# A change to a kernel

A Trainium2 kernel in raw Bass. Each change is traced through the code before it is run; then its result is given, and at the end why.

## The inputs

From the reference program:

~~~python
kernel_name = 'mk_recurrent_d1_jaxref_r8_b316b1'
~~~

The reference program's inputs, by name, type and shape:

~~~text
L0_attn_u: float32 [4, 256, 256]
L0_attn_W_in: float32 [1156, 256]
L0_attn_W_conv: float32 [640, 1, 4]
L0_attn_b_conv: float32 [640]
L0_attn_dt_bias: float32 [4]
L0_attn_A_log: float32 [4]
L0_attn_D: float32 [4]
L0_attn_norm_w: float32 [512]
L0_attn_W_out: float32 [256, 512]
L0_ffn_wg: float32 [256, 8]
L0_ffn_fc1_w: float32 [8, 256, 1024]
L0_ffn_fc1_b: float32 [8, 1024]
L0_ffn_fc2_w: float32 [8, 1024, 256]
L0_ffn_fc2_b: float32 [8, 256]
~~~

## The kernel

This version passes the check below. Parts that the changes do not touch are left out, as marked.

~~~python
from contextlib import ExitStack
import concourse.bass as bass
from concourse import mybir
F32 = mybir.dt.float32
BF16 = mybir.dt.bfloat16
I32 = mybir.dt.int32
U32 = mybir.dt.uint32
F16 = mybir.dt.float16
ALU = mybir.AluOpType
ACT = mybir.ActivationFunctionType
AX_X = mybir.AxisListType.X
P = 128
TAPS = 4
EPS = 1e-5
XN_SCALE = 1024.0
GATE_SCALE = 4096.0
TINY = 2.0 ** -43
EXP1 = float(1 << 23)
DROPPED = float(1 << 20)
def layer(nc, x, w_in_t, w_small, head_params, channel_params, w_out_t,
          fc1_w, fc1_b, fc2_w, fc2_b, out):
    TOKENS, DM = x.shape
    KD = DM // P
    TILES = TOKENS // P
    HEADS = head_params.shape[1] // 3
    DI = w_out_t.shape[0]
    HT = DI // P
    STATE = (w_in_t.shape[1] - 2 * DI - HEADS) // 2
    EXPERTS, _, HIDDEN = fc1_w.shape
    FT = HIDDEN // P
    CHOICES = 2
    Q = CHOICES * TILES
    CAP = CHOICES * TOKENS // EXPERTS
    CH = CAP // P
    PARTS = 2
    SPAN = 512
    SPANS = TOKENS // SPAN
    SEQ = 256
    SEQS = TOKENS // SEQ
    NSMALL = HEADS + EXPERTS
    CTILES = HT + 1
    NX = CTILES * SPANS
    EARLY = CTILES
    NCONV = 7
    assert HT == HEADS and STATE == 64 and CH == 2 and KD == 2
    xn_dram = nc.dram_tensor("xn_rows", [TOKENS, PARTS * DM], F16).ap()
    moe_dram = nc.dram_tensor("moe_rows", [TOKENS, DM], F32).ap()
    decay_dram = nc.dram_tensor("decay_rows", [TILES * HEADS, P], F32).ap()
    with ExitStack() as ctx:
        def sb(name, shape, dt=F32):
            return ctx.enter_context(nc.sbuf_tensor(name, shape, dt))
        def sem(name):
            return ctx.enter_context(nc.semaphore(name))
        bank = [ctx.enter_context(nc.psum_tensor(f"bank{i}", [P, 512], F32)) for i in range(8)]
# ... lines 55 to 57 left out
        win = sb("win", [P, KD, w_in_t.shape[1]])
# ... lines 59 to 62 left out
        wout = sb("wout", [P, HT, DM])
# ... lines 64 to 71 left out
        ones = sb("ones", [P, P])
# ... lines 73 to 108 left out
        gsum = sb("gsum", [P, SEQ])
        rms = sb("rms", [P, 3, TILES])
# ... lines 111 to 124 left out
        to_half = sb("to_half", [P, EXPERTS])
        fc1_back = sb("fc1_back", [P, EXPERTS])
        eo = sb("eo", [P, 2, CH, DM])
        nothing = sb("nothing", [P, 2])
        zeros = eo[:, :, :, :].rearrange("p u h c -> p (u h c)")
        xn = hid[:, 0, :, :].rearrange("p f s -> p (f s)").rearrange("p (t c) -> p t c", c=DM)
        onehot = hid[:, 1, :, :].rearrange("p f s -> p (f s)").bitcast(F16).rearrange("p (q s) -> p q s", q=Q)
        x_tok = xn_t[:, :, :].rearrange("p k t -> p (k t)")[:, 0:2 * HT * P].rearrange(
            "p (c h l) -> p c h l", c=2, h=HT)
        s_out = win[:, :, :].rearrange("p k c -> p (k c)")[:, 0:TILES * (DM + 1)].rearrange(
            "p (t c) -> p t c", t=TILES)
        was_xh = xh[:, :, :, :].rearrange("p t a c -> p (t a c)").bitcast(F32)
        g = was_xh[:, 0:HT * SEQ].rearrange("p (h l) -> p h l", h=HT)
        gsq = was_xh[:, HT * SEQ:2 * HT * SEQ].rearrange("p (h l) -> p h l", h=HT)
        g_last = w1s[:, 0, 0, :, :].rearrange("p k f -> p (k f)").bitcast(F32).rearrange("p (h l) -> p h l", h=HT)
        gs = [g] * (SEQS - 1) + [g_last]
        def rows_of(a):
            return a.rearrange("p k f -> p (k f)").rearrange("p (t c) -> p t c", c=DM)
        moe, x_again, moe_s = rows_of(w1[:, 0, :, :]), rows_of(w1[:, 1, :, :]), w2[:, 0, :, :]
        x_loaded = [sem(f"x_loaded{i}") for i in range(2)]
# ... lines 145 to 159 left out
        dve_steps = sem("dve_steps")
# ... lines 161 to 216 left out
        mix_ready = sem("mix_ready")
        xt_psum = sem("xt_psum")
        xt_ready = sem("xt_ready")
        y_psum = sem("y_psum")
        y_read = sem("y_read")
        g_ready = sem("g_ready")
        gsq_ready = sem("gsq_ready")
        gsum_half = sem("gsum_half")
        b1_read = sem("b1_read")
        gsum_ready = sem("gsum_ready")
        s_psum = sem("s_psum")
        s_ready = sem("s_ready")
        x_reloaded = sem("x_reloaded")
        moe_loaded = [sem(f"moe_loaded{i}") for i in range(4)]
        moe_silu = sem("moe_silu")
        product_ready = sem("product_ready")
        out_ready = sem("out_ready")
        stored = sem("stored")
        x_v = x.rearrange("(t p) d -> p t d", p=P)
        xn_v = xn_dram.rearrange("(t p) d -> p t d", p=P)
        out_v = out.rearrange("(t p) d -> p t d", p=P)
        moe_v = moe_dram.rearrange("(t p) d -> p t d", p=P)
        win_v = w_in_t.rearrange("(k p) c -> p k c", p=P)
        w1_v = fc1_w.rearrange("e (k p) f -> e p k f", p=P)
        w2_v = fc2_w.rearrange("e (f p) d -> e p f d", p=P)
        decay_v = decay_dram.rearrange("(b r) l -> b (r l)", b=SEQS)
        HALF = TILES // 2
        E = EXPERTS
        dt_bias = heads[:, 0:HEADS]
        a_log = heads[:, HEADS:2 * HEADS]
        def d_skip(h):
            return heads[:, 2 * HEADS + h:2 * HEADS + h + 1]
        def tap(c, j):
            return taps[:, c * TAPS + j:c * TAPS + j + 1]
        def conv_bias(c):
            return chan[:, CTILES * TAPS + c:CTILES * TAPS + c + 1]
        def norm_w(h):
            return chan[:, CTILES * TAPS + CTILES + h:CTILES * TAPS + CTILES + h + 1]
        Z = [(m, n) for n in range(SPANS) for m in range(HT)]
        X = [(m, n) for n in range(SPANS) for m in [HT] + list(range(HT))]
        Z_BANK = [5, 6, 7, 4, 0, 1, 4, 0]
        X_BANK = [5, 6, 7]
        PROJ = ([("z", j) for j in range(6)] + [("x", 0), ("x", 1), ("x", 2), ("z", 6), ("z", 7)]
                + [("x", j) for j in range(3, NX)])
        WARM_UP = 14
        TRANSPOSED, FC1_BANKS, CB_BANK, Y_BANKS = 0, [1, 2, 3, 4], 5, [6, 7]
        S_BANKS = [Y_BANKS, Y_BANKS, [3, 4], Y_BANKS]
        NB1 = len(FC1_BANKS)
        FIRST_SUMS = bank[3][:, TILES * NSMALL:TILES * NSMALL + 2]
        B1_TOTALS = bank[3][:, TILES * NSMALL + 2:TILES * NSMALL + 2 + EXPERTS]
        TURNED = bank[3][0:TILES * HEADS, P:2 * P]
        TABLE = bank[2][:, P:P + CH * 4 * EXPERTS].rearrange("p (h j e) -> p h j e", h=CH, j=4)
        PRODUCTS = [(0, 0), (0, 1), (1, 0)]
        def proj_index(kind, j):
            return PROJ.index((kind, j)) + 1
        block = ctx.enter_context(nc.Block())
        @block.sync
        def _(sp):
            def load_w1(e):
                sp.dma_start(w1[:, e % 2, :, :], w1_v[e:e + 1].rearrange("e p k f -> (e p) k f")
                             ).then_inc(w1_loaded[e % 2], 16)
            def load_w2(e):
                sp.dma_start(w2[:, e % 3, :, :], w2_v[e:e + 1].rearrange("e p f d -> (e p) f d")
                             ).then_inc(w2_loaded[e % 3], 16)
                sp.dma_start(b2[:, e % 3, :], fc2_b[e:e + 1].to_broadcast([P, DM])).then_inc(b2_loaded[e % 3], 16)
            def load_decays(b):
                sp.dma_start(decays[:, :, :].rearrange("p h l -> p (h l)"),
                             decay_v[b:b + 1].to_broadcast([P, 2 * HEADS * P])).then_inc(decays_loaded, 16)
            for i in range(2):
                half = slice(i * HALF, (i + 1) * HALF)
                sp.dma_start(x_sb[:, half, :], x_v[:, half, :]).then_inc(x_loaded[i], 16)
            for n in range(2):
                c = slice(n * DI, DI if n == 0 else w_in_t.shape[1])
                sp.dma_start(win[:, :, c], win_v[:, :, c]).then_inc(win_loaded[n], 16)
            load_w1(0)
            load_w1(1)
            sp.wait_ge(zeros_ready, 1)
            for i in range(TOKENS // (4 * P)):
                dst = moe_dram[i * 4 * P:(i + 1) * 4 * P, :].rearrange("(p r) c -> p (r c)", p=P)
                sp.dma_start(dst, zeros).then_inc(moe_cleared, 16)
            load_w2(0)
            for i in range(2):
                half = slice(i * HALF, (i + 1) * HALF)
                sp.wait_ge(xn_split, (i + 1) * HALF)
                sp.dma_start(xn_v[:, half, :], xh[:, half, :, :].rearrange("p t a c -> p t (a c)")
                             ).then_inc(xn_stored, 16)
            load_w2(1)
            sp.dma_start(wout[:, :, :], w_out_t.rearrange("(h p) d -> p h d", p=P)).then_inc(wout_loaded, 16)
            load_w2(2)
            sp.wait_ge(w1_split, 1)
            load_w1(2)
            sp.wait_ge(decay_t_ready, 1)
            sp.dma_start(decay_dram, decay_t[:, :]).then_inc(decay_stored, 16)
            sp.wait_ge(decay_stored, 16)
            load_decays(0)
            sp.wait_ge(w1_split, 2)
            load_w1(3)
            for e in range(E):
                if e + 4 < E:
                    sp.wait_ge(w1_split, e + 3)
                    load_w1(e + 4)
                if e % 2 == 0 and e // 2 + 1 < SEQS:
                    sp.wait_ge(mix_scanned, 2 * HEADS * (e // 2 + 1))
                    load_decays(e // 2 + 1)
                if e == E - 3:
                    sp.wait_ge(w1_split, E)
                    sp.dma_start(x_again, x_v).then_inc(x_reloaded, 16)
                if e + 3 < E:
                    sp.wait_ge(fc2_psum, CH * (e + 1))
                    sp.wait_ge(eo_biased, CH * (e + 1))
                    load_w2(e + 3)
            for u in range(2):
                for h in range(CH):
                    sp.wait_ge(rows_scattered[u][h], 16 * E // 2)
            for i in range(4):
                t = slice(2 * i, 2 * i + 2)
                sp.dma_start(moe[:, t, :], moe_v[:, t, :]).then_inc(moe_loaded[i], 16)
            for i in range(4):
                t = slice(2 * i, 2 * i + 2)
                sp.wait_ge(out_ready, i + 1)
                sp.dma_start(out_v[:, t, :], moe[:, t, :]).then_inc(stored, 16)
            sp.wait_ge(stored, 64)
        @block.gpsimd
        def _(pool):
            G = nc.gpsimd
            G.memset(zeros, 0.0).then_inc(zeros_ready, 1)
            G.memset(ident_row[:, :], 0.0).then_inc(blanks_ready, 1)
            G.memset(ident16[:, :], 0.0).then_inc(blanks_ready, 1)
            G.memset(before16[:, :], 1.0).then_inc(blanks_ready, 1)
            pool.wait_ge(blanks_ready, 3)
            G.affine_select(out=ident[:, :], in_=ident[:, :], compare_op=ALU.not_equal, fill=1.0,
                            base=0, pattern=[[-1, P]], channel_multiplier=1).then_inc(masks_ready, 1)
            G.iota(prefer[:, :], pattern=[[-1, EXPERTS]], base=EXPERTS, channel_multiplier=0,
                   allow_small_or_imprecise_dtypes=True).then_inc(masks_ready, 1)
            G.affine_select(out=ident16[:, :], in_=ident16[:, :], compare_op=ALU.not_equal, fill=1.0,
                            base=0, pattern=[[-1, P]], channel_multiplier=1).then_inc(masks_ready, 1)
            G.affine_select(out=before16[:, :], in_=before16[:, :], compare_op=ALU.is_gt, fill=0.0,
                            base=0, pattern=[[1, P]], channel_multiplier=-1).then_inc(masks_ready, 1)
            G.memset(ones16[:, :], 1.0).then_inc(masks_ready, 1)
            G.memset(ones[:, :], 1.0).then_inc(masks_ready, 1)
            G.iota(slot_no[:, :], pattern=[[1, CAP]], base=0, channel_multiplier=0,
                   allow_small_or_imprecise_dtypes=True).then_inc(masks_ready, 1)
            G.iota(token_no[:, :], pattern=[[P, TILES]], base=1, channel_multiplier=1,
                   allow_small_or_imprecise_dtypes=True).then_inc(masks_ready, 1)
            G.memset(nothing[:, :], 0.0).then_inc(masks_ready, 1)
            for t in range(TILES):
                pool.wait_ge(xn_ready[t % 2], t // 2 + 1)
                G.tensor_copy(xh[:, t, 0, :], xn[:, t, :]).then_inc(xn_high, 1)
                pool.wait_ge(xn_high, t + 1)
                G.tensor_tensor(xh[:, t, 1, :], xn[:, t, :], xh[:, t, 0, :], ALU.subtract).then_inc(xn_split, 1)
                if t == 3:
                    pool.wait_ge(chan_loaded, 16)
                    G.tensor_scalar(taps[:, :], chan[:, 0:CTILES * TAPS], 1.0 / XN_SCALE, None, ALU.mult
                                    ).then_inc(taps_ready, 1)
                    pool.wait_ge(b1_loaded, 16)
                    G.tensor_tensor(b1_sq[:, :, :], b1[:, :, :], b1[:, :, :], ALU.mult).then_inc(b1_squared, 1)
            pool.wait_ge(decay_ready, 1)
            G.memset(decay[0:1, :, :, 0], 0.0).then_inc(decay_cut, 1)
            def gather(e):
                if e >= 2:
                    pool.wait_ge(slots_t_psum, e - 1)
                for h in range(CH):
                    G.indirect_dma_start(
                        out=slots[:, e % 2, h, :], out_offset=None, in_=xn_dram,
                        in_offset=bass.IndirectOffsetOnAxis(ap=gather_i[:, h, e:e + 1].bitcast(U32), axis=0),
                        bounds_check=TOKENS - 1, oob_is_err=False).then_inc(slots_loaded[e % 2], 16)
            pool.wait_ge(gathers_known, 1)
            pool.wait_ge(xn_stored, 32)
            gather(0)
            gather(1)
            gather(2)
            gather(3)
            pool.wait_ge(moe_cleared, 16 * TOKENS // (4 * P))
            pool.wait_ge(rows_known, 1)
            def scatter(e):
                u = e % 2
                for h in range(CH):
                    if e >= 1:
                        pool.wait_ge(rows_scattered[1 - u][h], 16 * ((e - 1) // 2 + 1))
                for h in range(CH):
                    pool.wait_ge(eo_ready, e * CH + h + 1)
                    G.indirect_dma_start(
                        out=moe_dram,
                        out_offset=bass.IndirectOffsetOnAxis(ap=row_i[:, h, e:e + 1].bitcast(U32), axis=0),
                        in_=eo[:, u, h, :], in_offset=None, bounds_check=TOKENS - 1,
                        oob_is_err=False, compute_op=ALU.add).then_inc(rows_scattered[u][h], 16)
            for e in range(E):
                if e + 4 < E:
                    gather(e + 4)
                scatter(e)
        @block.scalar
        def _(act):
            A = nc.scalar
            act.dma_start(wsmall[:, :, :], w_small.rearrange("(k p) c -> p k c", p=P)).then_inc(wsmall_loaded, 16)
            act.dma_start(heads[:, :], head_params[0:1, :].to_broadcast([P, 3 * HEADS])).then_inc(heads_loaded, 16)
            act.dma_start(chan[:, :], channel_params).then_inc(chan_loaded, 16)
            act.dma_start(b1[:, :, :], fc1_b).then_inc(b1_loaded, 16)
            def transposed(t):
                act.wait_ge(xn_t_psum, t + 1)
                A.copy(xn_t[:, :, t * P:(t + 1) * P],
                       bank[t % 2][:, 0:KD * P].rearrange("p (k c) -> p k c", k=KD)).then_inc(xn_t_ready, 1)
# ... lines 418 to 427 left out
            def square_w1(e):
                act.wait_ge(w1_loaded[e % 2], 16 * (e // 2 + 1))
                junk = w1s[:, e % 2, 0, :, :].rearrange("p k f -> p (k f)")
                A.activation(junk, w1[:, e % 2, :, :].rearrange("p k f -> p (k f)"), ACT.Square,
                             accum_out=squares[:, e:e + 1]).then_inc(w1_squared, 1)
            def high_w1(e):
                act.wait_ge(scales_ready, max(e, 1))
                act.wait_ge(w1_squared, e + 1)
                A.activation(w1s[:, e % 2, 0, :, :].rearrange("p k f -> p (k f)"),
                             w1[:, e % 2, :, :].rearrange("p k f -> p (k f)"), ACT.Copy,
                             scale=to_half[:, e:e + 1]).then_inc(w1_high, 1)
# ... lines 439 to 446 left out
            def silu_z(j):
                m, n = Z[j]
                act.wait_ge(proj_psum, proj_index("z", j))
                A.activation(zs[:, m, n * SPAN:(n + 1) * SPAN], bank[Z_BANK[j]][:, :], ACT.Silu,
                             scale=1.0 / XN_SCALE).then_inc(z_ready, 1)
# ... lines 452 to 459 left out
            def conv_silu(j):
                m, n = X[j]
                act.wait_ge(conv_ready, j + 1)
                dst = bc[:, n * SPAN:(n + 1) * SPAN] if m == HT else xc[:, m, n * SPAN:(n + 1) * SPAN]
                A.activation(dst, conv[:, j % NCONV, :], ACT.Silu, bias=conv_bias(m)).then_inc(conv_read, 1)
                if m == HT:
                    act.wait_ge(conv_read, j + 1)
# ... lines 467 to 485 left out
            for h in range(HT):
                A.activation(wout[:, h, :], wout[:, h, :], ACT.Copy, scale=norm_w(h)).then_inc(wout_scaled, 1)
            A.activation(nothing[:, 1:2], nothing[:, 0:1], ACT.Gelu)
            def gelus(e):
# ... lines 490 to 496 left out
            def copy_x(b):
                if b == 0:
                    act.wait_ge(proj_psum, len(PROJ))
                else:
                    act.wait_ge(y_psum, 2 * b)
                for c in range(2):
                    act.wait_ge(xt_psum, 2 * b + c + 1)
                    for h in range(HT):
                        A.activation(x_tok[:, c, h, :], bank[Y_BANKS[c]][:, h * P:(h + 1) * P], ACT.Copy,
                                     scale=dt_sb[:, 2 * b + c, h:h + 1]).then_inc(xt_ready, 1)
            def bias_rows(e):
                u = e % 2
                act.wait_ge(b2_loaded[e % 3], 16 * (e // 3 + 1))
                for h in range(CH):
                    if e >= 2:
                        act.wait_ge(rows_scattered[u][h], 16 * (e // 2))
                    A.activation(eo[:, u, h, :], b2[:, e % 3, :], ACT.Copy, scale=slot_gate[:, h, e:e + 1]
                                 ).then_inc(eo_biased, 1)
            def square_g(b):
                if b:
                    act.wait_ge(gsum_ready, b)
                for i in range(2):
                    act.wait_ge(g_ready, 2 * b + i + 1)
                    A.square(gsq[:, 2 * i:2 * i + 2, :], gs[b][:, 2 * i:2 * i + 2, :]).then_inc(gsq_ready, 1)
            def copy_s(b, chunks=(0, 1)):
                for c in chunks:
                    act.wait_ge(s_psum, 2 * b + c + 1)
                    A.copy(s_out[:, 2 * b + c, :], bank[S_BANKS[b][c]][:, 0:DM + 1]).then_inc(s_ready, 1)
            def silu_moe(i):
                t = slice(2 * i, 2 * i + 2)
                act.wait_ge(moe_loaded[i], 16)
                A.activation(moe_s[:, t, :], moe[:, t, :], ACT.Silu).then_inc(moe_silu, 1)
            gelus(0)
            square_w1(2)
            first_tap(6)
            first_tap(7)
            act.wait_ge(moe_cleared, 16 * TOKENS // (4 * P))
# ... lines 534 to 551 left out
                if e + 3 < E:
                    square_w1(e + 3)
                if e + 1 < E:
                    bias_rows(e + 1)
                if e % 2 == 1 and e < E - 1:
                    square_g(e // 2)
            copy_x(SEQS - 1)
            A.activation(nothing[:, 1:2], nothing[:, 0:1], ACT.Silu)
            square_g(SEQS - 1)
            copy_s(SEQS - 2)
            silu_moe(0)
            silu_moe(1)
            copy_s(SEQS - 1, (0,))
            silu_moe(2)
            silu_moe(3)
            copy_s(SEQS - 1, (1,))
        @block.vector
        def _(dve):
            V = nc.vector
            chained = [0]
            def step(ins):
                chained[0] += 1
                ins.then_inc(dve_steps, 1)
            def link(ins):
                step(ins)
                dve.wait_ge(dve_steps, chained[0])
            def stats(i):
                dve.wait_ge(x_loaded[i], 16)
                for t in range(i * HALF, (i + 1) * HALF):
                    step(V.bn_stats(bn[:, t, :], x_sb[:, t, :]))
                dve.wait_ge(dve_steps, chained[0])
                for t in range(i * HALF, (i + 1) * HALF):
                    step(V.bn_aggr(mv[:, t, :], bn[:, t, :]))
                dve.wait_ge(dve_steps, chained[0])
                half = slice(i * HALF, (i + 1) * HALF)
                V.tensor_scalar(stat[:, 9, half], mv[:, half, 1], EPS, None, ALU.add).then_inc(var_ready, 1)
            def normalise(i):
                half = slice(i * HALF, (i + 1) * HALF)
# ... lines 590 to 602 left out
            def over_e(a):
                return a.unsqueeze(2).to_broadcast([P, a.shape[1], EXPERTS])
# ... lines 605 to 615 left out
            def r(ins):
                r_count[0] += 1
                ins.then_inc(router_steps, 1)
            def d(ins):
                d_count[0] += 1
                ins.then_inc(dt_steps, 1)
            def after_r():
                dve.wait_ge(router_steps, r_count[0])
            def after_d():
                dve.wait_ge(dt_steps, d_count[0])
# ... lines 626 to 713 left out
            def power(to, exponents, slope, at_zero):
                return V.tensor_scalar(to.bitcast(I32), exponents.bitcast(I32), slope * EXP1,
                                       float(127 + at_zero) * EXP1, ALU.mult, ALU.add)
# ... lines 717 to 728 left out
            def scales(e):
                one = slice(e, e + 1)
                dve.wait_ge(sums_psum, e)
                V.tensor_scalar(sums[:, one], bank[TRANSPOSED][:, 0:1], b1_total[:, one], TINY, ALU.add, ALU.max
                                ).then_inc(sums_read, 1)
                dve.wait_ge(sums_read, e)
                link(V.tensor_scalar(exps[:, one].bitcast(U32), sums[:, one].bitcast(U32), 24, None,
                                     ALU.logical_shift_right))
                step(power(to_half[:, one], exps[:, one], -1.0, 77))
                link(power(fc1_back[:, one], exps[:, one], 1.0, -77 - 10))
                dve.sem_inc(scales_ready, 1)
            def low_w1(e):
                dve.wait_ge(w1_high, e + 1)
                V.scalar_tensor_tensor(w1s[:, e % 2, 1, :, :].rearrange("p k f -> p (k f)"),
                                       w1[:, e % 2, :, :].rearrange("p k f -> p (k f)"), to_half[:, e:e + 1],
                                       w1s[:, e % 2, 0, :, :].rearrange("p k f -> p (k f)"),
                                       ALU.mult, ALU.subtract).then_inc(w1_split, 1)
            def convolve(js):
                for d in range(1, TAPS):
                    for j in js:
                        m, n = X[j]
                        src = bank[X_BANK[j % 3]][:, :].rearrange("p (b l) -> p b l", l=SEQ)
                        acc = conv[:, j % NCONV, :].rearrange("p (b l) -> p b l", l=SEQ)
                        if d == 1:
                            dve.wait_ge(tap_ready, j + 1)
                        else:
                            dve.wait_ge(conv_steps, 2 * js[0] + (d - 2) * len(js) + js.index(j) + 1)
                        V.scalar_tensor_tensor(acc[:, :, d:], src[:, :, 0:SEQ - d], tap(m, TAPS - 1 - d),
                                               acc[:, :, d:], ALU.mult, ALU.add
                                               ).then_inc(conv_steps if d < TAPS - 1 else conv_ready, 1)
            after_r()
            V.tensor_tensor(hotpay[:, :, :, :], hot[:, :, :].unsqueeze(2).to_broadcast([P, Q, 4, EXPERTS]),
# ... lines 761 to 781 left out
            def turn_slots(e):
                dve.wait_ge(slots_t_psum, e + 1)
                V.tensor_copy(slots_t[:, e % 2, :, :, :].rearrange("p a k s -> p (a k s)"),
                              bank[TRANSPOSED][:, :].bitcast(F16)).then_inc(slots_t_ready, 1)
            def scan_mix(b):
                dve.wait_ge(decays_loaded, 16 * (b + 1))
                if b:
                    dve.wait_ge(y_psum, 2 * b)
                for h in range(HEADS):
                    V.tensor_tensor_scan(mix0[:, h, :], decays[:, h, :], ident_row[:, :], 0.0, ALU.mult, ALU.add
                                         ).then_inc(mix_scanned, 1)
                    V.tensor_tensor_scan(mix1[:, h, :], decays[:, h, P:SEQ], ident_row[:, 0:P], 0.0,
                                         ALU.mult, ALU.add).then_inc(mix_scanned, 1)
            def finish_mix(b):
                dve.wait_ge(cb_psum, b + 1)
                dve.wait_ge(mix_scanned, 2 * HEADS * (b + 1))
                V.tensor_tensor(mix0[:, :, :], mix0[:, :, :],
                                bank[CB_BANK][:, 0:SEQ].unsqueeze(1).to_broadcast([P, HEADS, SEQ]), ALU.mult
                                ).then_inc(mix_ready, 1)
                V.tensor_tensor(mix1[:, :, :], mix1[:, :, :],
                                bank[CB_BANK][:, SEQ:SEQ + P].unsqueeze(1).to_broadcast([P, HEADS, P]), ALU.mult
                                ).then_inc(mix_ready, 1)
            def gated(b):
                now = slice(b * SEQ, (b + 1) * SEQ)
                g = gs[b]
                if 0 < b < SEQS - 1:
                    dve.wait_ge(s_psum, 2 * b)
                for i in range(2):
                    dve.wait_ge(y_psum, 2 * b + i + 1)
                    for h in (2 * i, 2 * i + 1):
                        V.scalar_tensor_tensor(g[:, h, :], xc[:, h, now], d_skip(h),
                                               bank[Y_BANKS[i]][:, (h % 2) * SEQ:(h % 2 + 1) * SEQ],
                                               ALU.mult, ALU.add).then_inc(y_read, 1)
                    two = slice(2 * i, 2 * i + 2)
                    dve.wait_ge(y_read, b * HT + 2 * i + 2)
                    V.tensor_tensor(g[:, two, :], g[:, two, :], zs[:, two, now], ALU.mult).then_inc(g_ready, 1)
            def sum_heads(b):
                dve.wait_ge(gsq_ready, 2 * b + 2)
                V.tensor_tensor(gsq[:, 0:2, :], gsq[:, 0:2, :], gsq[:, 2:4, :], ALU.add).then_inc(gsum_half, 1)
                dve.wait_ge(gsum_half, b + 1)
                if b:
                    dve.wait_ge(s_psum, 2 * b)
                V.tensor_tensor(gsum[:, :], gsq[:, 0, :], gsq[:, 1, :], ALU.add).then_inc(gsum_ready, 1)
            def expert_rows(e):
                u = e % 2
                dve.wait_ge(eo_biased, CH * (e + 1))
                dve.wait_ge(dve_steps, chained[0])
                for h in range(CH):
                    dve.wait_ge(fc2_psum, e * CH + h + 1)
                    V.scalar_tensor_tensor(eo[:, u, h, :], bank[FC1_BANKS[h]][:, 0:DM], slot_gate[:, h, e:e + 1],
                                           eo[:, u, h, :], ALU.mult, ALU.add).then_inc(eo_ready, 1)
            def normalise_rows(first, end):
                dve.wait_ge(s_ready, end)
                ms, y_, t_ = (rms[:, k, first:end] for k in range(3))
                link(V.tensor_scalar(ms, s_out[:, first:end, DM], 1.0 / DI, EPS, ALU.mult, ALU.add))
                link(V.tensor_scalar(y_.bitcast(U32), ms.bitcast(U32), 1, None, ALU.logical_shift_right))
                link(V.tensor_scalar(y_.bitcast(I32), y_.bitcast(I32), -1.0, float(0x5F3759DF), ALU.mult, ALU.add))
                for _ in range(3):
                    link(V.tensor_tensor(t_, y_, y_, ALU.mult))
                    link(V.scalar_tensor_tensor(t_, t_, -0.5, ms, ALU.mult, ALU.mult))
                    link(V.scalar_tensor_tensor(y_, t_, 1.5, y_, ALU.add, ALU.mult))
                for t in range(first, end):
                    step(V.tensor_scalar(s_out[:, t, 0:DM], s_out[:, t, 0:DM], rms[:, 1, t:t + 1], None, ALU.mult))
            turn_slots(0)
            convolve([3])
            link(V.tensor_scalar(row_t[:, :, :], table[:, :, 0, :], 0.0, DROPPED, ALU.is_equal, ALU.mult))
            V.scalar_tensor_tensor(row_i[:, :, :], table[:, :, 0, :], -1.0, row_t[:, :, :], ALU.add, ALU.add
                                   ).then_inc(rows_known, 1)
            link(V.tensor_tensor(slot_gate[:, :, :], table[:, :, 1, :], table[:, :, 2, :], ALU.add))
            link(V.tensor_tensor(slot_gate[:, :, :], slot_gate[:, :, :], table[:, :, 3, :], ALU.add))
            V.tensor_scalar(slot_gate[:, :, :], slot_gate[:, :, :], 1.0 / GATE_SCALE, None, ALU.mult
                            ).then_inc(gates_known, 1)
# ... lines 854 to 858 left out
            dve.wait_ge(gates_known, 1)
            for e in range(E):
                b = e // 2
                if e % 2 == 1 and e < E - 1:
                    finish_mix(b)
                if e + 2 < E:
                    scales(e + 2)
                if e % 2 == 1 and e < E - 1:
                    gated(b)
                if e == 0:
                    convolve([8, 9])
                    scan_mix(0)
                if e + 2 < E:
                    low_w1(e + 2)
                    turn_slots(e + 2)
                if e == E - 2:
                    scan_mix(b)
                if e == E - 1:
                    finish_mix(b)
                if e % 2 == 1 and e < E - 1:
                    sum_heads(b)
                expert_rows(e)
                if e % 2 == 1 and b + 2 < SEQS:
                    scan_mix(b + 1)
            normalise_rows(0, 4)
            gated(SEQS - 1)
            sum_heads(SEQS - 1)
            normalise_rows(4, 6)
            def multiply(i):
                t = slice(2 * i, 2 * i + 2)
                dve.wait_ge(moe_silu, i + 1)
                V.tensor_tensor(moe[:, t, :], s_out[:, t, 0:DM], moe_s[:, t, :], ALU.mult).then_inc(product_ready, 1)
            def add_x(i):
                t = slice(2 * i, 2 * i + 2)
                dve.wait_ge(product_ready, i + 1)
                V.tensor_tensor(moe[:, t, :], moe[:, t, :], x_again[:, t, :], ALU.add).then_inc(out_ready, 1)
            dve.wait_ge(dve_steps, chained[0])
            dve.wait_ge(x_reloaded, 16)
            for i in range(3):
                multiply(i)
                add_x(i)
            normalise_rows(6, 8)
            dve.wait_ge(dve_steps, chained[0])
            multiply(3)
            add_x(3)
        @block.tensor
        def _(pe):
            T = nc.tensor
            pe.wait_ge(zeros_ready, 1)
            for _ in range(WARM_UP):
                T.matmul(bank[7][:, 0:P], zeros[:, 0:P], zeros[:, 0:P], start=True, stop=True)
            pe.wait_ge(masks_ready, 1)
            def small_products(t):
                pe.wait_ge(xn_t_ready, t + 1)
                for k in range(KD):
                    last = T.matmul(bank[3][:, t * NSMALL:(t + 1) * NSMALL], xn_t[:, k, t * P:(t + 1) * P],
                                    wsmall[:, k, :], start=(k == 0), stop=(k == KD - 1))
                return last
            def transposes(i):
                for t in range(i * HALF, (i + 1) * HALF):
                    pe.wait_ge(xn_ready[t % 2], t // 2 + 1)
                    if t >= 2:
                        pe.wait_ge(xn_t_ready, t - 1)
                    for k in range(KD):
                        last = T.transpose(bank[t % 2][:, k * P:(k + 1) * P], xn[:, t, k * P:(k + 1) * P], ident[:, :])
                    last.then_inc(xn_t_psum, 1)
                    if t == 2:
                        pe.wait_ge(wsmall_loaded, 16)
                    if t >= i * HALF + 2:
                        small_products(t - 2)
                small_products((i + 1) * HALF - 2)
                return small_products((i + 1) * HALF - 1)
            Z_BEFORE = {4: ("t", 8), 5: ("t", 8), 6: ("z", 3), 7: ("z", 4)}
            def project(kind, j):
                m, n = (Z if kind == "z" else X)[j]
                pe.wait_ge(win_loaded[0 if kind == "z" else 1], 16)
                pe.wait_ge(xn_t_ready, (n + 1) * HALF)
                if kind == "z" and j in Z_BEFORE:
                    what, count = Z_BEFORE[j]
                    pe.wait_ge(xn_t_ready if what == "t" else z_ready, count if what == "t" else count + 1)
                if kind == "x":
                    if j < 3:
                        pe.wait_ge(z_ready, j + 1)
                    else:
                        pe.wait_ge(conv_ready, j - 2)
                c = m * P if kind == "z" else DI + m * P
                dst = bank[Z_BANK[j] if kind == "z" else X_BANK[j % 3]]
                for k in range(KD):
                    last = T.matmul(dst[:, :], win[:, k, c:c + P], xn_t[:, k, n * SPAN:(n + 1) * SPAN],
                                    start=(k == 0), stop=(k == KD - 1))
                last.then_inc(proj_psum, 1)
            def place_products():
                pe.wait_ge(hot_ready, 1)
                T.matmul(bank[2][:, 0:Q * EXPERTS], before16[:, :], hot[:, :, :].rearrange("p q e -> p (q e)"),
                         start=True, stop=False)
                for n in range(Q - 1):
                    dst = bank[2][:, (n + 1) * EXPERTS:Q * EXPERTS].rearrange("p (q e) -> p q e", e=EXPERTS)
                    last = T.matmul(dst, ones16[:, :],
                                    hot[:, n, :].unsqueeze(1).to_broadcast([P, Q - 1 - n, EXPERTS]),
                                    start=False, stop=(n == Q - 2))
                last.then_inc(place_psum, 1)
            def table_products():
                pe.wait_ge(hotpay_ready, 1)
# ... lines 962 to 969 left out
            def first_squares():
                pe.wait_ge(exp_in_ready, 2)
                pe.wait_ge(w1_squared, 2)
                pe.wait_ge(b1_summed, 1)
                T.matmul(FIRST_SUMS, ones[:, :], squares[:, 0:2], start=True, stop=True)
                T.matmul(B1_TOTALS, ones[:, :], b1_sum[:, :], start=True, stop=True).then_inc(sums_psum, 1)
            def weight_squares(e):
                pe.wait_ge(w1_squared, e + 1)
                T.matmul(bank[TRANSPOSED][:, 0:1], ones[:, :], squares[:, e:e + 1], start=True, stop=True
                         ).then_inc(sums_psum, 1)
            def turn_decays():
                pe.wait_ge(decay_cut, 1)
                pe.wait_ge(sums_read, 1)
                T.transpose(TURNED, decay[:, :, :, :].rearrange("p b h c -> p (b h c)"), ident[:, :]).then_inc(decay_psum, 1)
            def turn_slots(e):
                pe.wait_ge(slots_loaded[e % 2], 32 * (e // 2 + 1))
                if e == 0:
                    pe.wait_ge(masks_ready, 3)
                    pe.wait_ge(z_ready, 8)
                else:
                    pe.wait_ge(slots_t_ready, e)
                    if e >= 2:
                        pe.wait_ge(sums_read, e)
                dst = bank[TRANSPOSED][:, :].bitcast(F16)
                for h in range(CH):
                    for k in range(PARTS * KD):
                        last = T.transpose(dst[:, k * CAP + h * P:k * CAP + (h + 1) * P],
                                           slots[:, e % 2, h, k * P:(k + 1) * P], ident16[:, :])
                last.then_inc(slots_t_psum, 1)
            def fc1(e, tiles):
                pe.wait_ge(slots_t_ready, e + 1)
                pe.wait_ge(w1_split, e + 1)
                for f in tiles:
                    if f >= NB1:
                        pe.wait_ge(hid_ready, e * FT + f - NB1 + 1)
                    elif e >= 2 and f < CH:
                        pe.wait_ge(eo_ready, (e - 2) * CH + f + 1)
                    elif e:
                        pe.wait_ge(hid_ready, (e - 1) * FT + f + NB1 + 1)
                    dst = bank[FC1_BANKS[f % NB1]][:, 0:CAP]
                    for k in range(KD):
                        for a, b in PRODUCTS:
                            last = T.matmul(dst, w1s[:, e % 2, a, k, f * P:(f + 1) * P], slots_t[:, e % 2, b, k, :],
                                            start=(k == 0 and (a, b) == PRODUCTS[0]),
                                            stop=(k == KD - 1 and (a, b) == PRODUCTS[-1]))
                    last.then_inc(fc1_psum, 1)
            def fc2(e, h):
                pe.wait_ge(w2_loaded[e % 3], 16 * (e // 3 + 1))
# ... lines 1018 to 1023 left out
                for f in range(FT):
                    last = T.matmul(dst, hid[:, e % 2, f, rows], w2[:, e % 3, f, :], start=(f == 0), stop=(f == FT - 1))
                last.then_inc(fc2_psum, 1)
            def channels(b):
                now, later = slice(b * SEQ, (b + 1) * SEQ), slice(b * SEQ + P, (b + 1) * SEQ)
                n = b * SEQ // SPAN
                pe.wait_ge(c_moved[n], 16)
                pe.wait_ge(conv_read, (n + 1) * CTILES)
                if b == 0:
                    pe.wait_ge(conv_ready, NX)
                else:
                    pe.wait_ge(mix_ready, 2 * b)
                T.matmul(bank[CB_BANK][:, 0:SEQ], bc[0:STATE, b * SEQ:b * SEQ + P], c_low[:, now],
                         start=True, stop=True)
                T.matmul(bank[CB_BANK][:, SEQ:SEQ + P], bc[0:STATE, later], c_low[:, later],
                         start=True, stop=True).then_inc(cb_psum, 1)
                for c in range(2):
                    if b == SEQS - 1:
                        pe.wait_ge(y_read, HT * b)
                    elif b:
                        pe.wait_ge(s_ready, 2 * (b - 1) + c + 1)
                    for h in range(HT):
                        last = T.transpose(bank[Y_BANKS[c]][:, h * P:(h + 1) * P],
                                           xc[:, h, b * SEQ + c * P:b * SEQ + (c + 1) * P], ident[:, :])
                    last.then_inc(xt_psum, 1)
            def mixed(b):
                pe.wait_ge(xt_ready, 2 * HT * (b + 1))
                pe.wait_ge(mix_ready, 2 * b + 2)
                for h in range(HEADS):
                    dst = bank[Y_BANKS[h // 2]][:, (h % 2) * SEQ:(h % 2 + 1) * SEQ]
                    T.matmul(dst, x_tok[:, 0, h, :], mix0[:, h, :], start=True, stop=False)
                    last = T.matmul(dst[:, P:SEQ], x_tok[:, 1, h, :], mix1[:, h, :], start=False, stop=True)
                    if h % 2:
                        last.then_inc(y_psum, 1)
            def out_proj(b):
                pe.wait_ge(wout_scaled, HT)
                pe.wait_ge(g_ready, 2 * b + 2)
                for c in range(2):
                    tokens = slice(c * P, (c + 1) * P)
                    dst = bank[S_BANKS[b][c]]
                    for h in range(HT):
                        T.matmul(dst[:, 0:DM], gs[b][:, h, tokens], wout[:, h, :],
                                 start=(h == 0), stop=(h == HT - 1))
                    pe.wait_ge(gsum_ready, b + 1)
                    T.matmul(dst[:, DM:DM + 1], gsum[:, tokens], ones[:, 0:1],
                             start=True, stop=True).then_inc(s_psum, 1)
            transposes(0)
            project("z", 0)
            project("z", 1)
            transposes(1).then_inc(small_psum, 1)
            for j in (2, 3, 4):
                project("z", j)
            pe.wait_ge(masks_ready, 6)
            place_products()
            first_squares()
# ... lines 1079 to 1091 left out
            fc1(0, range(FT))
            turn_slots(1)
            project("x", 6)
            project("x", 7)
            for e in range(E):
                if e + 1 < E:
                    fc1(e + 1, range(CH))
                    if e + 2 < E:
                        weight_squares(e + 2)
                    fc1(e + 1, range(CH, FT))
                if e == 0:
                    for j in (8, 9):
                        project("x", j)
                if e % 2 == 1 and e < E - 1:
                    mixed(e // 2)
                if e + 2 < E:
                    turn_slots(e + 2)
                for h in range(CH):
                    fc2(e, h)
                if e % 2 == 0:
                    channels(e // 2)
                elif e < E - 3:
                    out_proj(e // 2)
            mixed(SEQS - 1)
            out_proj(SEQS - 2)
            out_proj(SEQS - 1)
def kernel(**inputs):
    import numpy as np
    import concourse.bacc as bacc
    from concourse.bass_utils import run_bass_kernel_spmd
    a = {k.split("_", 2)[2]: np.asarray(v) for k, v in inputs.items()}
    di, heads, taps = a["W_out"].shape[1], a["A_log"].shape[0], a["W_conv"].shape[2]
    w_in_t = np.ascontiguousarray(a["W_in"].T)
    small0 = w_in_t.shape[1] - heads
    ctiles = a["W_conv"].shape[0] // P
    channels = np.concatenate([
        a["W_conv"].reshape(ctiles, P, taps).transpose(1, 0, 2).reshape(P, ctiles * taps),
        a["b_conv"].reshape(ctiles, P).T, a["norm_w"].reshape(di // P, P).T], axis=1)
    e, hidden = a["fc1_b"].shape
    arrays = {
        "x": a["u"].reshape(-1, a["u"].shape[-1]),
        "w_in_t": w_in_t,
        "w_small": np.concatenate([w_in_t[:, small0:], a["wg"]], axis=1),
        "head_params": np.concatenate([a["dt_bias"], a["A_log"], a["D"]])[None],
        "channel_params": channels,
        "w_out_t": a["W_out"].T,
        "fc1_w": a["fc1_w"],
        "fc1_b": a["fc1_b"].reshape(e, hidden // P, P).transpose(2, 0, 1),
        "fc2_w": a["fc2_w"],
        "fc2_b": a["fc2_b"],
    }
    arrays = {k: np.ascontiguousarray(v) for k, v in arrays.items()}
    nc = bacc.Bacc("TRN2", target_bir_lowering=False, num_devices=1)
    args = [nc.dram_tensor(k, v.shape, mybir.dt.from_np(v.dtype), kind="ExternalInput").ap() for k, v in arrays.items()]
    args.append(nc.dram_tensor("out", arrays["x"].shape, F32, kind="ExternalOutput").ap())
    layer(nc, *args)
    r = run_bass_kernel_spmd(nc, [arrays], core_ids=[0])
    return r.results[0]["out"].reshape(a["u"].shape)
~~~

## The check

Each version is built for the chip and then run in the instruction-level simulator with its race detector on. The run must end, and the outputs must be finite and agree with the reference within bounds. A version can fail by a data race, a semaphore race, a deadlock, NaN or inf, wrong values, a read of memory that it has not written, or a refusal by the build. The simulator fills memory that was never written with NaN and refuses most reads of bytes that still belong to an earlier tile.

## Change 1, to the kernel above

~~~diff
--- before.py
+++ after.py
@@ -131,8 +131,7 @@
         onehot = hid[:, 1, :, :].rearrange("p f s -> p (f s)").bitcast(F16).rearrange("p (q s) -> p q s", q=Q)
         x_tok = xn_t[:, :, :].rearrange("p k t -> p (k t)")[:, 0:2 * HT * P].rearrange(
             "p (c h l) -> p c h l", c=2, h=HT)
-        s_out = win[:, :, :].rearrange("p k c -> p (k c)")[:, 0:TILES * (DM + 1)].rearrange(
-            "p (t c) -> p t c", t=TILES)
+        s_out = win[:, :, :].rearrange("p k c -> p (k c)")[:, 0:4 * DM].rearrange("p (t c) -> p t c", c=DM)
         was_xh = xh[:, :, :, :].rearrange("p t a c -> p (t a c)").bitcast(F32)
         g = was_xh[:, 0:HT * SEQ].rearrange("p (h l) -> p h l", h=HT)
         gsq = was_xh[:, HT * SEQ:2 * HT * SEQ].rearrange("p (h l) -> p h l", h=HT)
@@ -224,12 +223,14 @@
         gsum_half = sem("gsum_half")
         b1_read = sem("b1_read")
         gsum_ready = sem("gsum_ready")
+        rows_summed = sem("rows_summed")
         s_psum = sem("s_psum")
         s_ready = sem("s_ready")
         x_reloaded = sem("x_reloaded")
         moe_loaded = [sem(f"moe_loaded{i}") for i in range(4)]
         moe_silu = sem("moe_silu")
         product_ready = sem("product_ready")
+        early_out = sem("early_out")
         out_ready = sem("out_ready")
         stored = sem("stored")
         x_v = x.rearrange("(t p) d -> p t d", p=P)
@@ -263,6 +264,7 @@
         S_BANKS = [Y_BANKS, Y_BANKS, [3, 4], Y_BANKS]
         NB1 = len(FC1_BANKS)
         FIRST_SUMS = bank[3][:, TILES * NSMALL:TILES * NSMALL + 2]
+        ROW_SUMS = bank[CB_BANK][:, SEQ + P:SEQ + P + TILES]
         B1_TOTALS = bank[3][:, TILES * NSMALL + 2:TILES * NSMALL + 2 + EXPERTS]
         TURNED = bank[3][0:TILES * HEADS, P:2 * P]
         TABLE = bank[2][:, P:P + CH * 4 * EXPERTS].rearrange("p (h j e) -> p h j e", h=CH, j=4)
@@ -333,7 +335,10 @@
                 sp.dma_start(moe[:, t, :], moe_v[:, t, :]).then_inc(moe_loaded[i], 16)
             for i in range(4):
                 t = slice(2 * i, 2 * i + 2)
-                sp.wait_ge(out_ready, i + 1)
+                if i < 2:
+                    sp.wait_ge(early_out, i + 1)
+                else:
+                    sp.wait_ge(out_ready, i - 1)
                 sp.dma_start(out_v[:, t, :], moe[:, t, :]).then_inc(stored, 16)
             sp.wait_ge(stored, 64)
         @block.gpsimd
@@ -404,6 +409,11 @@
                 if e + 4 < E:
                     gather(e + 4)
                 scatter(e)
+            pool.wait_ge(x_reloaded, 16)
+            for i in range(2):
+                t = slice(2 * i, 2 * i + 2)
+                pool.wait_ge(product_ready, 2 * i + 2)
+                G.tensor_tensor(moe[:, t, :], moe[:, t, :], x_again[:, t, :], ALU.add).then_inc(early_out, 1)
         @block.scalar
         def _(act):
             A = nc.scalar
@@ -518,10 +528,10 @@
                 for i in range(2):
                     act.wait_ge(g_ready, 2 * b + i + 1)
                     A.square(gsq[:, 2 * i:2 * i + 2, :], gs[b][:, 2 * i:2 * i + 2, :]).then_inc(gsq_ready, 1)
-            def copy_s(b, chunks=(0, 1)):
-                for c in chunks:
+            def copy_s(b):
+                for c in range(2):
                     act.wait_ge(s_psum, 2 * b + c + 1)
-                    A.copy(s_out[:, 2 * b + c, :], bank[S_BANKS[b][c]][:, 0:DM + 1]).then_inc(s_ready, 1)
+                    A.copy(s_out[:, 2 * b + c, :], bank[S_BANKS[b][c]][:, 0:DM]).then_inc(s_ready, 1)
             def silu_moe(i):
                 t = slice(2 * i, 2 * i + 2)
                 act.wait_ge(moe_loaded[i], 16)
@@ -558,13 +568,8 @@
             copy_x(SEQS - 1)
             A.activation(nothing[:, 1:2], nothing[:, 0:1], ACT.Silu)
             square_g(SEQS - 1)
-            copy_s(SEQS - 2)
-            silu_moe(0)
-            silu_moe(1)
-            copy_s(SEQS - 1, (0,))
-            silu_moe(2)
-            silu_moe(3)
-            copy_s(SEQS - 1, (1,))
+            for i in range(4):
+                silu_moe(i)
         @block.vector
         def _(dve):
             V = nc.vector
@@ -820,7 +825,7 @@
                 V.tensor_tensor(gsq[:, 0:2, :], gsq[:, 0:2, :], gsq[:, 2:4, :], ALU.add).then_inc(gsum_half, 1)
                 dve.wait_ge(gsum_half, b + 1)
                 if b:
-                    dve.wait_ge(s_psum, 2 * b)
+                    dve.wait_ge(rows_summed, 2 * b)
                 V.tensor_tensor(gsum[:, :], gsq[:, 0, :], gsq[:, 1, :], ALU.add).then_inc(gsum_ready, 1)
             def expert_rows(e):
                 u = e % 2
@@ -830,18 +835,31 @@
                     dve.wait_ge(fc2_psum, e * CH + h + 1)
                     V.scalar_tensor_tensor(eo[:, u, h, :], bank[FC1_BANKS[h]][:, 0:DM], slot_gate[:, h, e:e + 1],
                                            eo[:, u, h, :], ALU.mult, ALU.add).then_inc(eo_ready, 1)
-            def normalise_rows(first, end):
-                dve.wait_ge(s_ready, end)
-                ms, y_, t_ = (rms[:, k, first:end] for k in range(3))
-                link(V.tensor_scalar(ms, s_out[:, first:end, DM], 1.0 / DI, EPS, ALU.mult, ALU.add))
+            def row_scales(b):
+                dve.wait_ge(rows_summed, 2 * b + 2)
+                ms, y_, t_ = (rms[:, k, 2 * b:2 * b + 2] for k in range(3))
+                link(V.tensor_scalar(ms, ROW_SUMS[:, 2 * b:2 * b + 2], 1.0 / DI, EPS, ALU.mult, ALU.add))
                 link(V.tensor_scalar(y_.bitcast(U32), ms.bitcast(U32), 1, None, ALU.logical_shift_right))
                 link(V.tensor_scalar(y_.bitcast(I32), y_.bitcast(I32), -1.0, float(0x5F3759DF), ALU.mult, ALU.add))
                 for _ in range(3):
                     link(V.tensor_tensor(t_, y_, y_, ALU.mult))
                     link(V.scalar_tensor_tensor(t_, t_, -0.5, ms, ALU.mult, ALU.mult))
                     link(V.scalar_tensor_tensor(y_, t_, 1.5, y_, ALU.add, ALU.mult))
-                for t in range(first, end):
-                    step(V.tensor_scalar(s_out[:, t, 0:DM], s_out[:, t, 0:DM], rms[:, 1, t:t + 1], None, ALU.mult))
+            def multiply(i):
+                dve.wait_ge(moe_silu, i + 1)
+                if i < 2:
+                    dve.wait_ge(s_ready, 2 * i + 2)
+                for c in range(2):
+                    t = 2 * i + c
+                    if i >= 2:
+                        dve.wait_ge(s_psum, t + 1)
+                    rows = s_out[:, t, :] if i < 2 else bank[S_BANKS[i][c]][:, 0:DM]
+                    V.scalar_tensor_tensor(moe[:, t, :], rows, rms[:, 1, t:t + 1], moe_s[:, t, :],
+                                           ALU.mult, ALU.mult).then_inc(product_ready, 1)
+            def add_x(i):
+                t = slice(2 * i, 2 * i + 2)
+                dve.wait_ge(product_ready, 2 * i + 2)
+                V.tensor_tensor(moe[:, t, :], moe[:, t, :], x_again[:, t, :], ALU.add).then_inc(out_ready, 1)
             turn_slots(0)
             convolve([3])
             link(V.tensor_scalar(row_t[:, :, :], table[:, :, 0, :], 0.0, DROPPED, ALU.is_equal, ALU.mult))
@@ -865,14 +883,14 @@
                     scales(e + 2)
                 if e % 2 == 1 and e < E - 1:
                     gated(b)
+                if e % 2 == 0 and e:
+                    row_scales(b - 1)
                 if e == 0:
                     convolve([8, 9])
                     scan_mix(0)
                 if e + 2 < E:
                     low_w1(e + 2)
                     turn_slots(e + 2)
-                if e == E - 2:
-                    scan_mix(b)
                 if e == E - 1:
                     finish_mix(b)
                 if e % 2 == 1 and e < E - 1:
@@ -880,26 +898,17 @@
                 expert_rows(e)
                 if e % 2 == 1 and b + 2 < SEQS:
                     scan_mix(b + 1)
-            normalise_rows(0, 4)
+                if e == E - 2:
+                    scan_mix(b)
             gated(SEQS - 1)
             sum_heads(SEQS - 1)
-            normalise_rows(4, 6)
-            def multiply(i):
-                t = slice(2 * i, 2 * i + 2)
-                dve.wait_ge(moe_silu, i + 1)
-                V.tensor_tensor(moe[:, t, :], s_out[:, t, 0:DM], moe_s[:, t, :], ALU.mult).then_inc(product_ready, 1)
-            def add_x(i):
-                t = slice(2 * i, 2 * i + 2)
-                dve.wait_ge(product_ready, i + 1)
-                V.tensor_tensor(moe[:, t, :], moe[:, t, :], x_again[:, t, :], ALU.add).then_inc(out_ready, 1)
-            dve.wait_ge(dve_steps, chained[0])
+            multiply(0)
+            multiply(1)
+            row_scales(SEQS - 1)
             dve.wait_ge(x_reloaded, 16)
-            for i in range(3):
-                multiply(i)
-                add_x(i)
-            normalise_rows(6, 8)
-            dve.wait_ge(dve_steps, chained[0])
+            multiply(2)
             multiply(3)
+            add_x(2)
             add_x(3)
         @block.tensor
         def _(pe):
@@ -1062,11 +1071,14 @@
                     tokens = slice(c * P, (c + 1) * P)
                     dst = bank[S_BANKS[b][c]]
                     for h in range(HT):
-                        T.matmul(dst[:, 0:DM], gs[b][:, h, tokens], wout[:, h, :],
-                                 start=(h == 0), stop=(h == HT - 1))
-                    pe.wait_ge(gsum_ready, b + 1)
-                    T.matmul(dst[:, DM:DM + 1], gsum[:, tokens], ones[:, 0:1],
-                             start=True, stop=True).then_inc(s_psum, 1)
+                        last = T.matmul(dst[:, 0:DM], gs[b][:, h, tokens], wout[:, h, :],
+                                        start=(h == 0), stop=(h == HT - 1))
+                    last.then_inc(s_psum, 1)
+            def row_sums(b):
+                pe.wait_ge(gsum_ready, b + 1)
+                for c in range(2):
+                    T.matmul(ROW_SUMS[:, 2 * b + c:2 * b + c + 1], gsum[:, c * P:(c + 1) * P], ones[:, 0:1],
+                             start=True, stop=True).then_inc(rows_summed, 1)
             transposes(0)
             project("z", 0)
             project("z", 1)
@@ -1098,6 +1110,8 @@
                     fc1(e + 1, range(CH))
                     if e + 2 < E:
                         weight_squares(e + 2)
+                    if e % 2 == 0 and e:
+                        row_sums(e // 2 - 1)
                     fc1(e + 1, range(CH, FT))
                 if e == 0:
                     for j in (8, 9):
@@ -1114,6 +1128,7 @@
                     out_proj(e // 2)
             mixed(SEQS - 1)
             out_proj(SEQS - 2)
+            row_sums(SEQS - 1)
             out_proj(SEQS - 1)
 def kernel(**inputs):
     import numpy as np
~~~

### Trace

1. Hunks, in order.
- `s_out` shrinks to `[P, 4, DM]` inside `win`.
- New semaphores `rows_summed` and `early_out`.
- `ROW_SUMS` is columns 384:392 of bank 5, the bank of `CB_BANK`.
- SP stores tiles 0-3 on `early_out`, the rest on `out_ready`.
- Pool adds `x_again` to `moe` for i = 0, 1.
- `copy_s` copies DM columns; its tail calls go.
- `sum_heads` waits on `rows_summed`.
- `row_scales(b)` replaces the scale half of `normalise_rows`; new `multiply` and `add_x`.
- DVE runs `row_scales(b - 1)` at even e; `scan_mix(3)` moves behind `expert_rows(6)`.
- PE `out_proj` increments `s_psum` on its last head matmul; `row_sums(b)` runs at e = 2, 4, 6 and at the tail.

2. Sizes. The input shapes give HT = 4, TOKENS = 1024, TILES = 8, SEQS = 4, E = 8, DM = 256; eight entries of `Z_BANK` and CH = 2 agree. `ROW_SUMS` ends at 392 of 512. `s_out` needs 1024 floats where 2056 were used, so it fits.

3. Can `row_sums` deadlock? At e = 2, PE first runs `fc1(3, range(CH))`, which waits `eo_ready` for `expert_rows(1)`. DVE issues that behind `sum_heads(0)`, so `gsum_ready >= 1` was already needed. At e = 4 and 6 the same holds through `expert_rows(3)` and `expert_rows(5)`. In the other direction, `row_scales(0)` at DVE e = 2 needs `rows_summed >= 2`; PE reaches it using `w1_split >= 4`, `slots_t_ready >= 4` and `w1_squared >= 5`, none of which comes from later DVE work. No cycle appears.

4. Is `gsum` overwritten too early? `sum_heads(1)` waits `rows_summed >= 2`, both matmuls of b = 0; `sum_heads(3)` waits 6. Counts after `row_sums(0..3)` are 2, 4, 6, 8. The dropped `gsum_ready` wait in `out_proj` also implied that ACT had read `g`; before `gated(1)` rewrites `g`, DVE itself waited `gsq_ready >= 2` in `sum_heads(0)`, and `s_psum >= 2` covers the PE reads. Closed.

5. `s_out` users. `copy_s(0)` and `copy_s(1)` are called in left-out lines; `channels(1)` and `channels(2)` wait `s_ready` 2 and 4, which fits those two calls. They write tiles 0-3. `multiply(0)` waits `s_ready >= 2`, `multiply(1)` waits 4. Their source `win` was last read by `project("x", 9)` at PE e = 0, before any `s_psum`. `multiply(2)` reads banks 3, 4 behind `s_psum >= 5` and 6; `multiply(3)` reads banks 6, 7 behind 7 and 8. PE order b = 0, 1, 2, 3 gives those counts. Each `scalar_tensor_tensor` has at most one PSUM tensor input and fp32 SBUF for the rest, legal for VectorE.

6. Tail. `product_ready` rises by one per tile: Pool waits 2 and 4, `add_x(2)` 6, `add_x(3)` 8, all from one engine. Pool touches only SBUF and waits `x_reloaded`. SP waits `early_out` 1, 2 then `out_ready` 1, 2. `silu_moe` follows `square_g(3)`, which needs `g_ready` 8, hence `mixed(3)`, hence `fc2(6)`, the last reader of `w2` slot 0. `row_scales` links every step, so `rms` is complete before use.

7. Moved `scan_mix(3)`: it waits `decays_loaded` 64 (`load_decays(3)` needs `mix_scanned >= 24`, met by `scan_mix(2)` at e = 3) and `y_psum >= 6` from `mixed(2)` at PE e = 5. `finish_mix(3)` follows at e = 7 with `cb_psum >= 4`. Fine.

8. Do the flags in bank 5 spoil data? Every `row_sums` matmul has `start=True, stop=True` and nothing there accumulates. The Trainium skill's PSUM page says such a start clears bits over the bank, not data. Values survive.

9. Is the new PE write to bank 5 ordered behind DVE reads of it? `row_sums(0)` waits `gsum_ready >= 1`, and `mixed(0)` earlier waited `mix_ready >= 2`, so `finish_mix(0)` is done. For b = 1, 2, 3 the `mixed(b)` wait does the same. `row_sums(1)` writes bank 5 after `row_scales(0)`, through `gsum_ready >= 2`. Ordered.

10. Is the new DVE read ordered before the next PE write to bank 5? The read is `V.tensor_scalar(ms, ROW_SUMS[:, 2 * b:2 * b + 2], ...)`, at DVE e = 2 for b = 0. PE after `row_sums(0)` runs `fc1(3, range(CH, FT))`, `turn_slots(4)`, `fc2(2, h)`, then `channels(1)`, whose matmuls write `bank[CB_BANK][:, 0:SEQ]`. Waits on the way:
- `fc1(3)`: `hid_ready`, `w1_split >= 4`, `slots_t_ready >= 4`; the last two come from DVE e = 1.
- `turn_slots(4)`: `slots_t_ready >= 4`, `sums_read >= 4`. The latter is `scales(4)`, issued ahead of `row_scales(0)`.
- `fc2(2)`: partly left out; at h = 0 it cannot need `eo_ready` of expert 2, which itself needs `fc2(2)`, and at h = 1 it likely does not.
- `channels(1)`: `c_moved[0]`, `conv_read >= 5`, `mix_ready >= 2`, the last from e = 1.

`row_scales(0)` increments only `dve_steps`, which no printed PE, ACT or SP line waits for. The next DVE signals, `w1_split` 5 and `slots_t_ready` 5, are on PE first needed by `fc1(4)` at e = 3, behind `channels(1)`. Nothing printed orders the pair.

11. Does it matter with disjoint columns (384:386 against 0:384)? The Trainium skill's PSUM page says a TensorE write and a VectorE read on one bank and quadrant collide whatever the address, and asks for guarding by bank. All four quadrants are touched on both sides. The pair recurs as `row_scales(1)` with `channels(2)` and `row_scales(2)` with `channels(3)`. At e = 6 the gap on PE is the rest of `fc1(7)` plus `fc2(6)`. The older code guards banks even for disjoint columns: `turn_decays` waits `sums_read >= 1` before writing `TURNED` beside `FIRST_SUMS`.

12. Weighing. Counts, deadlock, values and legality all closed. What remains open is the bank 5 pair, `row_scales(b)` reading against `channels(b + 1)` writing, with no semaphore between. In time the read probably comes well before the write, so a detector that looks only at overlapping bytes or actual coincidence would let it by and the outputs would be right. A detector that asks for an order per bank reports it first at b = 0. The forecast is a data race of the PSUM bank kind, held with moderate confidence.

Verdict before the run: it fails with a data race (chance of passing: 40 in 100).

### Result

The version failed with a data race.

~~~text
PsumBankConflict: PSUM bank conflict (core 0): PE WRITE(bank5) and the earlier DVE READ(bank5) both use PSUM bank 5, partitions 0-31, and nothing orders them: the earlier instruction is DVE instruction #186 and engine PE is only synchronized with DVE instructions through #182.
Prior Instruction I-1083 : DVE TensorScalarPtr wait:S[rows_summed]>=2 out=[dt.float32@rms_set:[[24, 128], [1, 2]]] in=[dt.float32@bank5_set+384:[[512, 128], [1, 2]], 0.001953125, 0.00001] op0=AluOpType.mult reverse0=False op1=AluOpType.add reverse1=False apply_transpose=False is_tensor_scalar_addr=False is_scalar_tensor_tensor=False is_tensor_tensor_scan=False negate_second_output=False  update:S[dve_steps]++1
Current Instruction I-1983 :  PE Matmult wait:S[mix_ready]>=2 out=[dt.float32@bank5_set:[[512, 128], [1, 256]]] in=[dt.float32@c_low_set+256:[[1024, 64], [1, 256]], dt.float32@bc_set+256:[[1024, 64], [1, 128]]] start_tensor_calc=True stop_tensor_calc=True tile_size=(64, 128) tile_position=(0, 0) 
~~~

## Trying a fix

Step 10 found this pair: DVE #186 is `row_scales(0)` reading bank 5 from column 384, and the PE Matmult I-1983 is `channels(1)`, whose `mix_ready` >= 2 wait leaves PE synchronized only through #182. PE needs a signal from that read; step 11's two later pairs need it too.

~~~diff
--- before.py
+++ after.py
@@ -225,4 +225,5 @@
         gsum_ready = sem("gsum_ready")
         rows_summed = sem("rows_summed")
+        row_sums_read = sem("row_sums_read")
         s_psum = sem("s_psum")
         s_ready = sem("s_ready")
@@ -839,5 +840,7 @@
                 dve.wait_ge(rows_summed, 2 * b + 2)
                 ms, y_, t_ = (rms[:, k, 2 * b:2 * b + 2] for k in range(3))
-                link(V.tensor_scalar(ms, ROW_SUMS[:, 2 * b:2 * b + 2], 1.0 / DI, EPS, ALU.mult, ALU.add))
+                V.tensor_scalar(ms, ROW_SUMS[:, 2 * b:2 * b + 2], 1.0 / DI, EPS, ALU.mult, ALU.add
+                                ).then_inc(row_sums_read, 1)
+                dve.wait_ge(row_sums_read, b + 1)
                 link(V.tensor_scalar(y_.bitcast(U32), ms.bitcast(U32), 1, None, ALU.logical_shift_right))
                 link(V.tensor_scalar(y_.bitcast(I32), y_.bitcast(I32), -1.0, float(0x5F3759DF), ALU.mult, ALU.add))
@@ -1043,4 +1046,5 @@
                 else:
                     pe.wait_ge(mix_ready, 2 * b)
+                    pe.wait_ge(row_sums_read, b)
                 T.matmul(bank[CB_BANK][:, 0:SEQ], bc[0:STATE, b * SEQ:b * SEQ + P], c_low[:, now],
                          start=True, stop=True)
~~~

`channels(b)` now starts behind `row_scales(b - 1)`'s bank 5 read, for b = 1, 2, 3. No deadlock shows: PE issues `row_sums(b - 1)` earlier in the same turn, and DVE reaches the read with nothing needed from `channels(b)`. DVE's own wait keeps `ms` complete before its next use. The risks are one more semaphore and a second fault, hidden so far, in the reordered tail or in a left-out line; both look small. Chance of passing: 87 in 100.

The patched version passed the check.

The pass confirms that bank 5 is now ordered, that the added waits do not deadlock, and that the tail's values hold; the patched version was not run on a chip. The patch cures the fault at all three pairs: `channels(b)` waits for the read itself. It gives up only the freedom of those matmuls to start before `row_scales(b - 1)` has read. No other printed place needs the same mending. The `mix_ready` >= 2 wait named in the try is not what brings PE as far as #182: that signal comes from DVE's turn e = 1, and `turn_slots(4)` has already waited for the later `sums_read` >= 4 of `scales(4)`.

## Why change 1 failed

The rule that decides the case is per bank and partition quadrant, so disjoint columns do not help; the Trainium skill's page "PSUM — Partial Sum Buffer" states it. The original kernel had no such read: row sums sat in column DM of the `S_BANKS` banks and left through `copy_s`, and `channels(1)` and `channels(2)` waited on `s_ready` before they rewrote `Y_BANKS`.

On a chip, overlap in time would raise `PSUM_COLLISION` and could corrupt the read. Nothing forbids the overlap, though the PE work in between makes it improbable (not run).

The trace in hindsight. Step 10 decided it, with step 11 giving the bank rule; both hold. Recounted: `product_ready` 2, 4, 6, 8; `mix_scanned` 24 for `load_decays(3)`; `s_psum` 5 to 8 for the last four tiles; `w1_split` and `slots_t_ready` 5 on PE first needed by `fc1(4)`, behind `channels(1)`. These hold too.

Step 5 rested on left-out calls of `copy_s`, and step 10 partly on the left-out lines of `fc2`; the message shows that those lines bring no order that reaches the read. Step 12's doubt whether the detector looks only at overlapping bytes is settled: it does not. The patched version's pass also supports the no-deadlock finding of step 3 in the simulator.

To carry over. When small results are moved into spare columns of a PSUM bank that another engine also uses, check that each access to them is ordered, by one semaphore or a chain of them, against every access of another engine to the same bank and quadrant, even where the columns are disjoint.
